# A change to a kernel

A Trainium2 kernel in raw Bass for eight cores. Each change is traced through the code before it is run; then its result is given, and at the end why.

## The inputs

From the reference program:

~~~python
kernel_name = 'mk_macaron_d1_jaxref_4096_92d49c'
def setup_inputs(seed: int = 0):
    np.random.seed(seed)
    _w = jnp.asarray
    def _L0_attn_setup():
        import jax, jax.numpy as jnp
        import numpy as np
        BH = 32
        BW = 32
        key = jax.random.key(seed)
        k1, k2, k3, k4 = jax.random.split(key, 4)
        B, S, K, N = (2, 2048, 4096, 4096)
        data = jax.random.normal(k1, (B, S, K), dtype=jnp.float32)
        weight = jax.random.normal(k2, (N, K), dtype=jnp.float32) * 0.02
        bias = jax.random.normal(k3, (N,), dtype=jnp.float32) * 0.02
        Nb, Kb = (N // BH, K // BW)
        block_on = jax.random.uniform(k4, (Nb, Kb)) < 0.3
        mask = jnp.repeat(jnp.repeat(block_on, BH, axis=0), BW, axis=1).astype(jnp.int32)
        return {'data': data, 'mask': mask, 'weight': weight, 'bias': bias}
    _L0_attn_in = _L0_attn_setup()
    def _L0_ffn_setup():
        import jax, jax.numpy as jnp
        import numpy as np
        HIDDEN = 4096
        INTER = 11008
        B, S = (4, 2048)
        def _qlinear(x, w_int8, scale):
            w = w_int8.astype(jnp.float32) * scale[:, None]
            return jnp.einsum('bsh,oh->bso', x, w)
        key = jax.random.key(seed)
        kx, kg, ku, kd, ksg, ksu, ksd = jax.random.split(key, 7)
        x = jax.random.normal(kx, (B, S, HIDDEN), dtype=jnp.float32)
        w_gate = jax.random.randint(kg, (INTER, HIDDEN), -128, 128, dtype=jnp.int32).astype(jnp.int8)
        w_up = jax.random.randint(ku, (INTER, HIDDEN), -128, 128, dtype=jnp.int32).astype(jnp.int8)
        w_down = jax.random.randint(kd, (HIDDEN, INTER), -128, 128, dtype=jnp.int32).astype(jnp.int8)
        s_gate = jax.random.uniform(ksg, (INTER,), dtype=jnp.float32, minval=0.5, maxval=1.5) * 0.01
        s_up = jax.random.uniform(ksu, (INTER,), dtype=jnp.float32, minval=0.5, maxval=1.5) * 0.01
        s_down = jax.random.uniform(ksd, (HIDDEN,), dtype=jnp.float32, minval=0.5, maxval=1.5) * 0.01
        return {'x': x, 'w_gate': w_gate, 's_gate': s_gate, 'w_up': w_up, 's_up': s_up, 'w_down': w_down, 's_down': s_down}
    _L0_ffn_in = _L0_ffn_setup()
    _d = {
        "L0_attn_data": _L0_attn_in["data"],
        "L0_attn_mask": _L0_attn_in["mask"],
        "L0_attn_weight": _L0_attn_in["weight"],
        "L0_attn_bias": _L0_attn_in["bias"],
        "L0_ffn_w_gate": _L0_ffn_in["w_gate"],
        "L0_ffn_s_gate": _L0_ffn_in["s_gate"],
        "L0_ffn_w_up": _L0_ffn_in["w_up"],
        "L0_ffn_s_up": _L0_ffn_in["s_up"],
        "L0_ffn_w_down": _L0_ffn_in["w_down"],
        "L0_ffn_s_down": _L0_ffn_in["s_down"],
    }
    _x0 = _d["L0_attn_data"]
    _d["L0_attn_data"] = jax.random.normal(jax.random.fold_in(jax.random.key(seed), 1), (2, 4096, 4096), dtype=_x0.dtype)
    del _x0
    return _d
~~~

## The kernel

This version passes the check below. Parts that the changes do not touch are left out, as marked.

~~~python
import contextlib
import numpy as np
import concourse.bass as bass
import concourse.mybir as mybir
from concourse.bass_utils import run_bass_kernel_spmd
F32 = mybir.dt.float32
F16 = mybir.dt.float16
BF16 = mybir.dt.bfloat16
I8 = mybir.dt.int8
I32 = mybir.dt.int32
U8 = mybir.dt.uint8
ALU = mybir.AluOpType
AF = mybir.ActivationFunctionType
AX = mybir.AxisListType
NCORE = 8
D = 4096
TOK = 1024
TH = 512
NP = 43
NQ = 16
# ... lines 21 to 27 stand in the diff
NL = 6
JP1, JP6, JP5, JP2, JP7, JP3, JP4 = range(7)
BANK_OF = {JP4: 0, JP1: 0, JP2: 0, JP6: 1, JP7: 1, JP5: 2, JP3: 2}
OPENS = (JP4, JP1, JP6, JP5)
ORD_STD = (JP4, JP1, JP6, JP5, JP7, JP2, JP3)
ORD_LATE = (JP1, JP2, JP6, JP5, JP7, JP3, JP4)
XREG = 16384
PLACE = (0, 2, 3, 4, 5, 6, 1)
WOFF = 7 * XREG
WPAR = 7 * 4096
TOFF = WOFF + 2 * WPAR
# ... lines 39 to 43 left out
        self.k, self.kind, self.idx, self.grp = k, kind, idx, grp
# ... lines 45 to 49 left out
        self.f, self.kind, self.idx, self.chunk, self.n = f, kind, idx, chunk, n
        self.mode = mode
        self.order = ORD_LATE if mode == "late" else ORD_STD
        self.units = []
        self.first = self.last = False
        self.stats = kind == "d" and f == 0 and chunk == len(CHUNKS) - 1
        self.gp = f * NP + idx if kind == "gu" else None
        self.gs = f * (NP - 1) + idx - 1 if kind == "gu" else None
# ... lines 58 to 60 left out
    groups = []
# ... lines 62 to 66 left out
        for c, (p0, p1) in enumerate(CHUNKS):
# ... lines 68 to 81 left out
def build_nc():
    nc = bass.Bass("TRN2", target_bir_lowering=False)
    x_in = nc.dram_tensor("x", [TOK, D], F32, kind="ExternalInput").ap()
    xt_in = nc.dram_tensor("xt", [32, 2, 128, TH], F32, kind="ExternalInput").ap()
    wg = nc.dram_tensor("wg", [NP, 4, 128, 2048], I8, kind="ExternalInput").ap()
    wu = nc.dram_tensor("wu", [NP, 4, 128, 2048], I8, kind="ExternalInput").ap()
    wd = [nc.dram_tensor(f"wd{c}", [NQ, 4, 128, (p1 - p0) * 128], I8,
                         kind="ExternalInput").ap()
          for c, (p0, p1) in enumerate(CHUNKS)]
    wa = nc.dram_tensor("wa", [32, 128, 4096], F32, kind="ExternalInput").ap()
    mask = nc.dram_tensor("mask", [D, D], I32, kind="ExternalInput").ap()
    sgv_d = nc.dram_tensor("sgv", [128, 86], F32, kind="ExternalInput").ap()
    suv_d = nc.dram_tensor("suv", [128, 86], F32, kind="ExternalInput").ap()
    sdv_d = nc.dram_tensor("sdv", [128, 32], F32, kind="ExternalInput").ap()
    bia_d = nc.dram_tensor("bia", [128, 32], F32, kind="ExternalInput").ap()
    idf_d = nc.dram_tensor("idf", [128, 128], F32, kind="ExternalInput").ap()
    idh_d = nc.dram_tensor("idh", [128, 128], F16, kind="ExternalInput").ap()
    onef_d = nc.dram_tensor("onef", [128, 128], F32, kind="ExternalInput").ap()
    ind4_d = nc.dram_tensor("ind4", [128, 4], F32, kind="ExternalInput").ap()
    rbuf = nc.dram_tensor("rbuf", [32, 2, 128, TH], F32).ap()
# ... lines 102 to 107 stand in the diff
    arena_h = arena.__enter__()
    base = nc.lookup_mloc(arena_h).addr
    def sb(name, shape, dtype, off):
        return nc.alloc_sbuf_tensor_at(name, shape, dtype, offset=base + off)
    def wslot(par, s):
        return WOFF + par * WPAR + s * 4096
# ... lines 114 to 118 left out
    S1C, S4C, S5C, U2, U3 = [
        [sb(f"{n}{r}", [128, TH], F32, TOFF + r * 10240 + i * 2048) for r in range(2)]
        for i, n in enumerate(("S1C", "S4C", "S5C", "U2_", "U3_"))]
    HT = sb("HT", [128, 8 * TH], F16, TOFF + 20480)
# ... lines 123 to 136 stand in the diff
          3: [sb(f"RLB{i}", [128, 2 * TH], F32, wslot(p, s))
              for i, (p, s) in enumerate(((0, 1), (0, 2), (1, 1), (1, 2)))]}
# ... lines 139 to 142 left out
    AWOFF = [PLACE[2] * XREG + 8192, PLACE[4] * XREG, PLACE[4] * XREG + 8192,
             PLACE[1] * XREG, PLACE[1] * XREG + 8192, PLACE[2] * XREG,
# ... lines 145 to 154 stand in the diff
        co[0] += nbytes
        return t
    SGV = const("SGV", [128, 86], F32, 352)
    SUV = const("SUV", [128, 86], F32, 352)
    SDV = const("SDV", [128, 32], F32, 128)
    BIA = const("BIA", [128, 32], F32, 128)
    IDF = const("IDF", [128, 128], F32, 512)
    IDH = const("IDH", [128, 128], F16, 256)
    ONEF = const("ONEF", [128, 128], F32, 512)
    IND4 = const("IND4", [128, 4], F32, 32)
# ... lines 165 to 168 left out
    SD1 = const("SD1", [128, 8], F32, 32)
    RS1 = const("RS1", [128, 8], F32, 32)
    NB1 = const("NB1", [128, 8], F32, 32)
    SMX = const("SMX", [128, 2], F32, 32)
    SRW = const("SRW", [1, 2], F32, 32)
    SBC = const("SBC", [128, 2], F32, 32)
    SAL = const("SAL", [128, 2], F32, 32)
    assert co[0] <= 209216
    def region(r):
        return XALL[:, PLACE[r] * 8192:(PLACE[r] + 1) * 8192]
# ... lines 179 to 183 left out
    groups = make_groups()
    NG = len(groups)
    PERF = NG // 2
    units = [u for g in groups for u in g.units]
    KF = len(units) // 2
# ... lines 189 to 205 left out
    NSEQ = 8 * 48
# ... lines 207 to 212 left out
    EV = ([(nt, h) for h in range(2) for nt in range(NF)]
          + [(nt, h) for nt in range(NF, NAT - NL) for h in range(2)]
          + [(nt, h) for h in range(2) for nt in range(NAT - NL, NAT)])
    EVI = {e: i for i, e in enumerate(EV)}
    EL0, EL1 = 64 - 2 * NL, 64 - NL
    def abank(nt, h):
# ... lines 219 to 232 stand in the diff
    PERG = 7
# ... lines 234 to 236 left out
        lo = PERG * (g.idx - 2)
        return list(range(lo, min(lo + PERG, 256)))
    st = contextlib.ExitStack()
    with st:
        PS = [st.enter_context(nc.psum_tensor(f"PS{i}", [128, 512], F32))
              for i in range(8)]
        def sem(name):
            return st.enter_context(nc.semaphore(name))
        c_init = sem("c_init")
# ... lines 246 to 249 left out
        h_ld = [sem(f"h_ld{r}") for r in range(7)]
        m_ld = sem("m_ld")
        b_ld = sem("b_ld")
# ... lines 253 to 268 stand in the diff
        pe_tr = sem("pe_tr")
        pe_msk = sem("pe_msk")
        pe_stat = sem("pe_stat")
        pe_at = [sem(f"pe_at{h}") for h in range(2)]
# ... lines 273 to 280 left out
        ac_sq = sem("ac_sq")
        ac_msq = sem("ac_msq")
        ac_mean = sem("ac_mean")
        ac_std = sem("ac_std")
# ... lines 285 to 290 stand in the diff
        dv_t2 = sem("dv_t2")
        dv_t3 = sem("dv_t3")
        dv_t4 = sem("dv_t4")
        dv_s = [sem(f"dv_s{i}") for i in range(4)]
# ... lines 295 to 303 left out
        dv_as = sem("dv_as")
# ... lines 305 to 314 left out
        dv_at = sem("dv_at")
        block = st.enter_context(nc.Block())
        XORDER = [(i // 4, i % 4) for i in range(8)]
        def pre_pieces(grp):
            if grp.f or grp.kind == "gu" or grp.chunk != 1 or grp.idx == 0:
# ... lines 320 to 325 stand in the diff
        def w_cnt(u):
            return 16 * (u.k // 2 + 1)
        def pool_prog(g):
# ... lines 329 to 334 left out
            def w_load(u, quad):
                n = u.n * 128
                if u.kind == "d":
                    src = wd[u.grp.chunk][u.idx]
                else:
                    src = (wg if u.kind == "g" else wu)[u.idx]
                old = u.k - 2
                if old >= 0:
                    g.wait_ge(pe_j[(JP1, JP2, JP7, JP4)[quad]], old + 1)
                    if quad == 0:
                        g.wait_ge(dv_s[2], old + 1)
                    if quad == 1:
                        g.wait_ge(dv_s[3], old + 1)
                    if quad == 3:
                        g.wait_ge(dv_s[0], old + 1)
                if u.k == KF and quad in (0, 3):
                    g.wait_ge(dv_ap, 32)
                if u.k == KF and quad in (1, 2):
                    g.wait_ge(pe_at[1], 25)
                if u.k == KF + 1 and quad == 0:
                    g.wait_ge(dv_wtm, NAT - NPRE)
                if u.k == KF + 1 and quad in (1, 2):
                    g.wait_ge(pe_at[1], 27)
                g.dma_start(w_slot(u, quad)[:, 0:n], src[quad]).then_inc(
                    w_ld[u.par][quad], 16)
            def a_load(nt):
                if nt < NAW:
# ... lines 362 to 375 stand in the diff
                        a_load(nt)
                else:
                    g.wait_ge(x_ld[2], 16)
                plain_load(f, 1)
# ... lines 380 to 396 stand in the diff
                if i >= 3:
# ... lines 398 to 418 left out
            def r_load(s):
                if s % 192 >= NRT:
                    sy.wait_ge(r_st[s % NRT], 16 * (s // NRT))
                    if 128 <= s - NRT < 192:
                        sy.wait_ge(ac_sq, s - NRT - 127)
                        sy.wait_ge(dv_as, s - NRT - 127)
                dk, h = r_tile(s)
                src = xt_in if s < 64 else rbuf
                sy.dma_start(RT[s % NRT][:], src[dk][h]).then_inc(r_ld[s % NRT], 16)
# ... lines 428 to 432 left out
            def ln_load(ln, i):
                s = LNB[ln] * 32 + i
                h, dk = i // 16, 2 * (i % 16)
                if i >= 4:
                    sy.wait_ge(dv_ap, s - 3)
                elif ln == 2:
                    sy.wait_ge(pe_j[(JP4, JP1, JP6, JP5)[i]], KF - 1)
                    sy.wait_ge(dv_s[(0, 2, 3, 1)[i]], KF - 1)
                elif i == 2:
                    sy.wait_ge(dv_wtm, NAT - NPRE)
                elif i == 3:
                    sy.wait_ge(pe_at[1], 26)
                for d in (dk, dk + 1):
                    if ln == 2:
# ... lines 447 to 471 stand in the diff
                    nxt = gs[gi + 1] if gi + 1 < len(gs) else None
                    if grp.kind == "gu":
# ... lines 474 to 476 left out
                        continue
# ... lines 478 to 484 stand in the diff
                            sy.wait_ge(dv_bmt, 1)
                            sy.dma_start(bmd, BMT[:]).then_inc(b_st, 16)
# ... lines 487 to 513 stand in the diff
                src = bass.AP(bmd.tensor, bmd.offset + sub * 128,
                              [[0, 32], [512, 32], [1, 128]])
# ... lines 516 to 538 stand in the diff
                ln_load(2, 3)
# ... lines 540 to 572 stand in the diff
            while i < 32:
                ln_load(3, i)
                i += 1
            ffn(1)
            for i in range(NRT):
# ... lines 578 to 591 stand in the diff
                    if gq == 2:
# ... lines 593 to 618 left out
            def bank_free(u, j):
# ... lines 620 to 637 left out
                elif v.kind == "u":
                    t.wait_ge(dv_h, 4 * v.grp.gp + HCNT["std"][0])
                else:
                    t.wait_ge(dv_r, 8 * v.grp.dn + 5 + v.role)
            def product(u, j):
# ... lines 643 to 649 stand in the diff
                        bank_free(u, 0)
                    else:
                        t.wait_ge(dv_t4, g.f + 1)
                        if u.kind == "g":
                            t.wait_ge(ac_sg[0], g.gs + 1)
# ... lines 655 to 708 left out
            def attend(nt, h, lo, hi):
                for kk in range(lo, hi):
                    ins = t.matmul(PS[abank(nt, h)][:],
                                   AW[nt % NAW][:, kk * 128:(kk + 1) * 128],
                                   xtile(kk, h), start=kk == 0, stop=kk == 31,
# ... lines 714 to 721 stand in the diff
# ... lines 722 to 747 left out
            for h in range(2):
                for nt in range(NAT - NL, NAT):
                    t.wait_ge(dv_wtm, nt - NPRE + 1)
                    t.wait_ge(dv_at, aprev[nt, h] + 1)
                    attend(nt, h, 0, 16)
                    if h == 1 and nt == NAT - NL:
                        stat(3, 0)
# ... lines 755 to 762 stand in the diff
                    if h == 0 and i == 12:
                        stat(3, 1)
# ... lines 765 to 781 stand in the diff
                             AF.Sqrt).then_inc(ac_sd, 1)
# ... lines 783 to 801 left out
# ... lines 802 to 809 stand in the diff
            def square(s_, src, dst):
                if s_ % 64 >= 2:
                    s.wait_ge(dv_aq, s_ - 1)
                s.activation(dst, src, AF.Square).then_inc(ac_sq, 1)
# ... lines 814 to 826 left out
            def late(grp):
# ... lines 828 to 843 left out
# ... lines 844 to 852 stand in the diff
                    else:
                        s.wait_ge(dv_r, 8 * prev.dn + 3)
# ... lines 855 to 869 stand in the diff
                for u in grp.units:
                    if prev.kind == "gu":
                        s.wait_ge(dv_h, 4 * prev.gp + HCNT[prev.mode][5])
                    else:
                        s.wait_ge(dv_r, 8 * prev.dn + 4)
# ... lines 875 to 905 stand in the diff
# ... lines 906 to 909 left out
            def ffn(f):
                gs = groups[f * PERF:(f + 1) * PERF]
                for x in range(4):
# ... lines 913 to 919 stand in the diff
# ... lines 920 to 931 left out
# ... lines 932 to 969 stand in the diff
# ... lines 970 to 983 left out
# ... lines 984 to 991 stand in the diff
                    v.wait_ge(pe_tr, 4 * (i - 1))
# ... lines 993 to 998 stand in the diff
                n = u.n * 128
                w = WSL[u.par]
                if u.k >= 2:
                    v.wait_ge(pe_j[JP5], u.k - 1)
                    v.wait_ge(pe_j[JP6], u.k - 1)
# ... lines 1004 to 1129 left out
            def add_sum(ln, n, h, first, src, ready, cnt):
                acc = {2: AC2, 3: AC3}[ln][0][h]
                v.wait_ge(ready, cnt)
                if first:
                    v.tensor_scalar_mul(acc[:], src[:], 1.0).then_inc(dv_as, 1)
                else:
                    v.wait_ge(dv_as, n)
                    v.tensor_tensor(acc[:], src[:], acc[:], ALU.add).then_inc(dv_as, 1)
            def add_sq(ln, n, h, first, src):
# ... lines 1139 to 1142 left out
                else:
                    v.wait_ge(dv_aq, n)
                    v.tensor_tensor(acc[:], src[:], acc[:], ALU.add).then_inc(dv_aq, 1)
            def down_sq(grp, t):
                n = 8 * grp.dn + t - 128
                add_sq(2, n, RTILES[t][2], n < 2, PS[6 + t % 2])
# ... lines 1149 to 1155 stand in the diff
                            mask_piece(todo.pop(0))
                sums_b(ua)
                sums_b(ub)
                mask_due(1)
# ... lines 1160 to 1172 stand in the diff
                    c22(ua)
# ... lines 1174 to 1190 left out
                for u in grp.units:
# ... lines 1192 to 1197 left out
                    c22(u)
# ... lines 1199 to 1206 stand in the diff
                r_add(ub, 5)
# ... lines 1208 to 1215 left out
                if grp.stats and grp.last:
# ... lines 1217 to 1235 stand in the diff
                u2(ua)
# ... lines 1237 to 1282 left out
            def wtm(nt):
                v.wait_ge(a_ld[nt % NAW], 16 * (nt // NAW + (nt % NAW >= NPRE)))
                if nt == NPRE:
                    v.wait_ge(b_ld, 16)
                w, b = AW[nt % NAW][:], BMEP[:]
                blocks = bass.AP(w.tensor, w.offset, [w.ap[0], [128, 32], [32, 4], [1, 32]])
                v.tensor_tensor(
                    blocks, blocks,
                    bass.AP(b.tensor, b.offset + nt * 4,
                            [b.ap[0], [128, 32], [1, 4], [0, 32]]),
# ... lines 1293 to 1306 stand in the diff
            def x_all(r):
                return region(r)[:, 0:8192]
# ... lines 1309 to 1355 left out
            for i in range(32):
# ... lines 1357 to 1361 left out
                if i == 7:
# ... lines 1363 to 1378 stand in the diff
                    wtm(nt + 3)
# ... lines 1380 to 1425 left out
    wa = np.ascontiguousarray(np.asarray(L0_attn_weight, dtype=np.float32)
                              .reshape(32, 128, 32, 128).transpose(0, 3, 2, 1)
                              ).reshape(32, 128, D)
# ... lines 1429 to 1459 left out
~~~

## The check

Each version is built for the chip and then run in the instruction-level simulator with its race detector on. The run must end, and the outputs must be finite and agree with the reference within bounds. A version can fail by a data race, a semaphore race, a deadlock, NaN or inf, wrong values, a read of memory that it has not written, or a refusal by the build. The simulator fills memory that was never written with NaN and refuses most reads of bytes that still belong to an earlier tile. The race detector takes semaphore waits and drains, with what follows from them, as order. Queue order serves between TensorE's matmuls and transposes, except in the row-tile case below; on another engine it does not order a compute instruction's write after an earlier compute instruction's read, whatever the distance. It also counts as data races, when nothing orders them, two engines on one PSUM bank and 32-partition quadrant, reads included; two matmuls from different row tiles of one tiling mode into one bank and quadrant; and two Pool instructions in which different Q7 cores both read or both write the same 16 partitions, the cores being counted from each operand's start partition. A wait on an engine's compute instruction covers its earlier compute instructions. Most reads of SBUF or PSUM bytes last written under another tensor's name are refused, padding included.

## Change 1, to the kernel above

~~~diff
--- before.py
+++ after.py
@@ -21,7 +21,8 @@
 CHUNKS = [(0, 15), (15, 29), (29, 43)]
 EPS = 1e-5
 NAT = 32
-NRT = 5
+NRT = 6
+NATT = 10
 NPRE = 7
 NAW = 9
 NF = 6
@@ -102,6 +103,7 @@
     hsp = nc.dram_tensor("hsp", [7, 128, NP * TH], F16).ap()
     bmd = nc.dram_tensor("bmd", [128, 128], BF16).ap()
     bmx = nc.dram_tensor("bmx", [128, D], BF16).ap()
+    bmc = nc.dram_tensor("bmc", [128, 1024], BF16).ap()
     awm = nc.dram_tensor("awm", [NPRE, 128, D], BF16).ap()
     out_d = nc.dram_tensor("out", [32, 2, 128, TH], F32, kind="ExternalOutput").ap()
     arena = nc.sbuf_tensor("ARENA", [128, 209216], U8)
@@ -123,14 +125,16 @@
     SG0 = sb("SG0", [128, TH], F32, TOFF + 28672)
     MSK = sb("MSK", [128, 512], I32, TOFF + 30720)
     RT = [sb(f"RT{i}", [128, TH], F32, TOFF + 20480 + 2048 * i) for i in range(NRT)]
-    TAIL = [PLACE[r] * XREG + 14 * 1024 for r in (0, 3, 5)]
-    AC2 = [[sb(f"AC2_{i}{h}", [128, TH], F32, (TAIL + [TOFF + 30720])[2 * i + h])
+    AC2 = [[sb(f"AC2_{i}{h}", [128, TH], F32,
+               PLACE[(0, 3, 5, 6)[2 * i + h]] * XREG + 14 * 1024)
             for h in range(2)] for i in range(2)]
     AC3 = [[sb(f"AC3_{i}{h}", [128, TH], F32, TOFF + 24576 + (2 * i + h) * 2048)
             for h in range(2)] for i in range(2)]
     MEAN = [sb(f"MEAN{h}", [128, TH], F32, TOFF + 4096 * h) for h in range(2)]
     RSTD = [sb(f"RSTD{h}", [128, TH], F32, TOFF + 4096 * h + 2048) for h in range(2)]
-    AT = [sb(f"AT{i}", [128, TH], F32, TOFF + 8192 + 2048 * i) for i in range(8)]
+    AT = [sb(f"AT{i}", [128, TH], F32,
+             TOFF + 8192 + 2048 * i if i < 8 else wslot(1, 6) + 2048 * (i - 8))
+          for i in range(NATT)]
     SQA = [sb(f"SQA{i}", [128, TH], F32, wslot(0, 5) + 2048 * i) for i in range(2)]
     RL = {2: [sb(f"RLA{i}", [128, 2 * TH], F32, wslot(0, s))
               for i, s in enumerate((6, 0, 1, 2))],
@@ -145,10 +149,9 @@
              wslot(0, 3), wslot(1, 2), wslot(1, 4)]
     AW = [sb(f"AW{i}", [128, D], BF16, AWOFF[i]) for i in range(NAW)]
     BMEP = sb("BMEP", [128, D], BF16, wslot(1, 0))
-    BMQ = [sb(f"BMQ{i}", [128, 1024], BF16, PLACE[r] * XREG + 14336)
-           for i, r in enumerate((0, 3, 5, 6))]
+    BMC = sb("BMC", [128, 1024], BF16, PLACE[0] * XREG + 14336)
     AP = [sb(f"AP{i}", [128, 1024], BF16, PLACE[r] * XREG + 14336)
-          for i, r in enumerate((1, 2, 4))]
+          for i, r in enumerate((1, 2, 4, 6))]
     co = [COFF]
     def const(name, shape, dtype, nbytes):
         t = sb(name, shape, dtype, co[0])
@@ -219,14 +222,14 @@
         if nt < NF:
             return (nt + 6 * h) % 8
         if nt >= NAT - NL:
-            return 4 * h + (nt - NAT + NL) % 4
-        return 2 * (nt % 2) + h
+            return 4 * (1 - h) + (nt - NAT + NL) % 4
+        return (4 + 2 * (nt - NF)) % 8 + h
     aprev = {}
     held = {}
     for i, e in enumerate(EV):
         aprev[e] = held.get(abank(*e))
         held[abank(*e)] = i
-    STATB = {2: ((0, 3), (6, 7)), 3: ((0, 1), (2, 3))}
+    STATB = {2: ((0, 3), (6, 7)), 3: ((4, 5), (2, 3))}
     LNB = {2: 0, 3: 1}
     ADONE = {2: (62, 64), 3: (64 + EL1, 128)}
     PLB = ((4, 5, 6, 7), (0, 1, 2, 3))
@@ -253,16 +256,16 @@
         a_ld = [sem(f"a_ld{i}") for i in range(NAW)]
         aw_ld = [sem(f"aw_ld{i}") for i in range(NPRE)]
         bq_ld = sem("bq_ld")
-        ap_ld = [sem(f"ap_ld{i}") for i in range(3)]
+        ap_ld = [sem(f"ap_ld{i}") for i in range(4)]
         r_ld = [sem(f"r_ld{i}") for i in range(NRT)]
         l_ld = [sem(f"l_ld{i}") for i in range(4)]
-        at_ld = [sem(f"at_ld{i}") for i in range(8)]
+        at_ld = [sem(f"at_ld{i}") for i in range(NATT)]
         r_st = [sem(f"r_st{i}") for i in range(NRT)]
-        at_st = [sem(f"at_st{i}") for i in range(8)]
+        at_st = [sem(f"at_st{i}") for i in range(NATT)]
         h_st = sem("h_st")
         b_st = sem("b_st")
         bx_st = sem("bx_st")
-        ap_st = [sem(f"ap_st{i}") for i in range(3)]
+        ap_st = [sem(f"ap_st{i}") for i in range(4)]
         pe_j = [sem(f"pe_j{j}") for j in range(7)]
         pe_pl = sem("pe_pl")
         pe_scl = sem("pe_scl")
@@ -285,6 +288,7 @@
         dv_scl = sem("dv_scl")
         dv_st6 = sem("dv_st6")
         dv_eps = sem("dv_eps")
+        dv_rs1 = sem("dv_rs1")
         dv_nb = sem("dv_nb")
         dv_t2a = sem("dv_t2a")
         dv_t1 = sem("dv_t1")
@@ -320,6 +324,8 @@
                 return []
             lo = 4 * (grp.idx - 1)
             return list(range(lo, lo + 4))
+        def at_cnt(e):
+            return 16 * (e // NATT + 1)
         K0 = groups[NP + NQ // 2 - 1].units[1].k
         def w_slot(u, quad):
             return WSL[u.par][(JP1, JP2, JP7, JP4)[quad]]
@@ -362,14 +368,33 @@
                     g.wait_ge(pe_j[(JP2, JP3)[nt - NPRE]], KF)
                 else:
                     g.wait_ge(pe_at[1], nt - NAW + 1)
+                    g.wait_ge(pe_at[0], nt - 3)
                 g.dma_start(AW[nt % NAW][:], wa[nt]).then_inc(a_ld[nt % NAW], 16)
             def piece_load(p):
-                if p < 3:
-                    g.wait_ge(pe_j[(JP6, JP5, JP7)[p]], K0 + 1)
+                if p < 4:
+                    g.wait_ge(pe_j[(JP6, JP5, JP7, JP4)[p]], K0 + 1)
                 else:
-                    g.wait_ge(ap_st[p % 3], 16 * (p // 3))
-                g.dma_start(AP[p % 3][:], wa[p // 4][:, (p % 4) * 1024:(p % 4 + 1) * 1024]
-                            ).then_inc(ap_ld[p % 3], 16)
+                    g.wait_ge(ap_st[p % 4], 16 * (p // 4))
+                g.dma_start(AP[p % 4][:], wa[p // 4][:, (p % 4) * 1024:(p % 4 + 1) * 1024]
+                            ).then_inc(ap_ld[p % 4], 16)
+            def h_load(grp, i):
+                p0, p1 = CHUNKS[grp.chunk]
+                n = p1 - p0
+                j, q = ORD_STD[i // 4], i % 4
+                lo, hi = n * q // 4, n * (q + 1) // 4
+                if q == 0:
+                    g.wait_ge(pe_j[j], grp.units[0].k)
+                if i == 0:
+                    g.wait_ge(h_st, 16 * (grp.f * NP + p1))
+                g.dma_start(region(j)[:, lo * TH:hi * TH],
+                            hsp[j][:, (p0 + lo) * TH:(p0 + hi) * TH]).then_inc(h_ld[j], 16)
+            due = [max(2 * (i // 4) + 1, 1 + i * 4 // 5) for i in range(28)]
+            def paced(grp, x, u):
+                for i in range(28):
+                    if due[i] == x:
+                        if i % 4:
+                            g.wait_ge(pe_j[ORD_STD[x % 14 // 2]], u.k + 1)
+                        h_load(grp, i)
             for f in range(2):
                 if f == 1:
                     for nt in range(NPRE, NAT):
@@ -380,17 +405,31 @@
                 plain_load(f, 0)
                 if f == 0:
                     g.wait_ge(x_ld[1], 48)
-                for grp in groups[f * PERF:(f + 1) * PERF]:
-                    todo = pre_pieces(grp)
-                    for quad in ((0, 1, 2, 3) if grp.mode == "late" else (3, 0, 2, 1)):
-                        for u in grp.units:
-                            w_load(u, quad)
-                        if todo:
-                            piece_load(todo.pop(0))
+                gs = groups[f * PERF:(f + 1) * PERF]
+                for gi, grp in enumerate(gs):
+                    if not grp.units:
+                        continue
+                    if grp.mode == "late":
+                        for quad in range(4):
+                            for u in grp.units:
+                                w_load(u, quad)
+                        continue
+                    for x in range(14):
+                        j, r = ORD_STD[x // 2], x % 2
+                        if j in (JP4, JP1, JP7, JP2):
+                            w_load(grp.units[r], {JP4: 3, JP1: 0, JP7: 2, JP2: 1}[j])
+                        if grp.first:
+                            paced(grp, x, gs[gi - 1].units[r])
+                        elif gs[gi - 1].first:
+                            paced(gs[gi - 1], 14 + x, gs[gi - 1].units[r])
+                    for p in pre_pieces(grp):
+                        piece_load(p)
         block.gpsimd(pool_prog)
         def sync_prog(sy):
             sy.dma_start(XIN[0][:, 0:2048], x_in[0:128, 0:2048]).then_inc(x_half, 16)
             sy.dma_start(XIN[0][:, 2048:4096], x_in[0:128, 2048:4096]).then_inc(x_ld[0], 16)
+            for dst, src in ((IDH, idh_d), (IDF, idf_d), (ONEF, onef_d)):
+                sy.dma_start(dst[:], src).then_inc(c_init, 16)
             for i, (h, tb) in enumerate(XORDER):
                 if i == 0:
                     continue
@@ -447,25 +486,25 @@
                         q = r_seq[d, h]
                         sy.wait_ge(r_st[q % NRT], 16 * (q // NRT + 1))
                     else:
-                        sy.wait_ge(at_st[2 * (d % 4) + h], 16 * (d // 4 + 1))
+                        e = EVI[d, h]
+                        sy.wait_ge(at_st[e % NATT], at_cnt(e))
                 r = rbuf[dk][h]
                 b = RL[ln][i % 4][:]
                 sy.dma_start(
                     bass.AP(b.tensor, b.offset, [b.ap[0], [TH, 2], [1, TH]]),
                     bass.AP(r.tensor, r.offset, [[TH, 128], [2 * 128 * TH, 2], [1, TH]])
                 ).then_inc(l_ld[i % 4], 16)
-            def at_load(nt, h):
-                if nt >= 4:
-                    e = EVI[nt - 4, h]
-                    sy.wait_ge(at_st[2 * (nt % 4) + h], 16 * (nt // 4))
-                    sy.wait_ge(dv_as, 64 + e + 1)
-                    sy.wait_ge(ac_sq, 64 + e + 1)
-                sy.dma_start(AT[2 * (nt % 4) + h][:], rbuf[nt][h]).then_inc(
-                    at_ld[2 * (nt % 4) + h], 16)
-            def at_store(nt, h):
-                sy.wait_ge(dv_at, EVI[nt, h] + 1)
-                sy.dma_start(rbuf[nt][h], AT[2 * (nt % 4) + h][:]).then_inc(
-                    at_st[2 * (nt % 4) + h], 16)
+            def at_load(e):
+                nt, h = EV[e]
+                if e >= NATT:
+                    sy.wait_ge(at_st[e % NATT], 16 * (e // NATT))
+                    sy.wait_ge(dv_as, 64 + e - NATT + 1)
+                    sy.wait_ge(ac_sq, 64 + e - NATT + 1)
+                sy.dma_start(AT[e % NATT][:], rbuf[nt][h]).then_inc(at_ld[e % NATT], 16)
+            def at_store(e):
+                nt, h = EV[e]
+                sy.wait_ge(dv_at, e + 1)
+                sy.dma_start(rbuf[nt][h], AT[e % NATT][:]).then_inc(at_st[e % NATT], 16)
             def ffn(f):
                 gs = groups[f * PERF:(f + 1) * PERF]
                 for gi, grp in enumerate(gs):
@@ -478,7 +517,7 @@
                     s0 = 8 * grp.dn
                     if grp.first and grp.chunk == 0:
                         sy.wait_ge(h_st, 16 * NP * (f + 1))
-                        for s in range(s0, s0 + 3):
+                        for s in range(s0, s0 + 5):
                             r_load(s)
                     if f == 0 and grp.chunk == 0:
                         if grp.idx == 1:
@@ -487,27 +526,21 @@
                         if 2 <= grp.idx < 6:
                             block_rows(grp.idx - 2)
                     if f == 0 and grp.chunk == 1 and grp.idx == 0:
-                        mask_quarters()
-                    todo = pre_pieces(grp)
+                        mask_first()
+                    for p in pre_pieces(grp):
+                        piece_store(p)
                     end = s0 + 8 if nxt is None else NSEQ
                     if nxt is None and f == 0:
                         before_attention()
                     for t in range(8):
                         s = s0 + t
-                        if todo and t in (0, 4):
-                            piece_store(todo.pop(0))
-                            if t == 0:
-                                piece_store(todo.pop(0))
-                        if nxt is None and f == 0 and t == 4:
-                            sy.wait_ge(pe_j[JP2], KF - 1)
-                            sy.wait_ge(dv_s[3], KF)
-                            aw_load(6)
-                            sy.dma_start(BMEP[:], bmx).then_inc(b_ld, 16)
+                        if nxt is None and f == 0 and t == 3:
+                            sy.wait_ge(pe_j[JP7], KF)
+                            aw_load(1)
+                            aw_load(2)
                         r_store(s)
-                        if s + 3 < end:
-                            r_load(s + 3)
-                    if todo:
-                        piece_store(todo.pop(0))
+                        if s + 5 < end:
+                            r_load(s + 5)
             def block_rows(sub):
                 if sub == 0:
                     sy.wait_ge(b_st, 16)
@@ -516,23 +549,26 @@
                 d = bmx[sub * 32:(sub + 1) * 32]
                 sy.dma_start(bass.AP(d.tensor, d.offset, [[D, 32], [128, 32], [1, 128]]),
                              src).then_inc(bx_st, 16)
-            def mask_quarters():
-                sy.wait_ge(bx_st, 64)
-                for q, j in enumerate((JP1, JP2, JP3, JP4)):
-                    sy.wait_ge(pe_j[j], K0 + 1)
-                    sy.dma_start(BMQ[q][:], bmx[:, q * 1024:(q + 1) * 1024]).then_inc(
-                        bq_ld, 16)
+                src = bass.AP(bmd.tensor, bmd.offset + sub * 128,
+                              [[0, 32], [512, 32], [1, 32]])
+                d = bmc[sub * 32:(sub + 1) * 32]
+                sy.dma_start(bass.AP(d.tensor, d.offset, [[1024, 32], [32, 32], [1, 32]]),
+                             src).then_inc(bx_st, 16)
+            def mask_first():
+                sy.wait_ge(bx_st, 128)
+                sy.wait_ge(pe_j[JP1], K0 + 1)
+                sy.dma_start(BMC[:], bmc).then_inc(bq_ld, 16)
             def piece_store(p):
                 sy.wait_ge(dv_am, p + 1)
                 sy.dma_start(awm[p // 4][:, (p % 4) * 1024:(p % 4 + 1) * 1024],
-                             AP[p % 3][:]).then_inc(ap_st[p % 3], 16)
+                             AP[p % 4][:]).then_inc(ap_st[p % 4], 16)
             def aw_load(nt):
                 sy.dma_start(AW[nt][:], awm[nt]).then_inc(aw_ld[nt], 16)
             def before_attention():
                 for i in range(3):
                     ln_load(2, i)
-                for i in range(3):
-                    sy.wait_ge(ap_st[i], 16 * len(range(i, 4 * NPRE, 3)))
+                for i in range(4):
+                    sy.wait_ge(ap_st[i], 16 * NPRE)
                 sy.wait_ge(pe_j[JP6], KF)
                 aw_load(3)
                 aw_load(4)
@@ -540,33 +576,35 @@
                 sy.wait_ge(pe_j[JP5], KF)
                 aw_load(5)
                 aw_load(0)
-                sy.wait_ge(pe_j[JP7], KF)
-                aw_load(1)
-                aw_load(2)
             ffn(0)
-            for i in range(4, 12):
+            for i in range(4, 8):
+                ln_load(2, i)
+            sy.wait_ge(pe_j[JP2], KF - 1)
+            sy.wait_ge(dv_s[3], KF)
+            aw_load(6)
+            for i in range(8, 12):
                 ln_load(2, i)
             for i in range(NRT):
                 sy.wait_ge(r_st[i], 16 * len(range(i, 192, NRT)))
             sy.wait_ge(dv_as, 64)
             sy.wait_ge(ac_sq, 64)
-            for nt in range(4):
-                for h in range(2):
-                    at_load(nt, h)
-            for i in range(12, 32):
+            for e in range(NATT):
+                at_load(e)
+            for i in range(12, 18):
                 ln_load(2, i)
-            for e, (nt, h) in enumerate(EV[:EL1]):
+            sy.dma_start(BMEP[:], bmx).then_inc(b_ld, 16)
+            for i in range(18, 32):
+                ln_load(2, i)
+            for e in range(EL1):
                 if e == EL0:
                     for i in range(4):
                         ln_load(3, i)
-                at_store(nt, h)
-                if e >= 2 and EV[e - 2][0] + 4 < NAT:
-                    at_load(EV[e - 2][0] + 4, EV[e - 2][1])
+                at_store(e)
+                if e >= 2 and e + NATT - 2 < 64:
+                    at_load(e + NATT - 2)
             i = 4
             for e in range(EL1, 64):
-                at_store(*EV[e])
-                if e >= EL1 + 1 and EV[e - 1][0] + 4 < NAT:
-                    at_load(EV[e - 1][0] + 4, EV[e - 1][1])
+                at_store(e)
                 for _ in range(2):
                     ln_load(3, i)
                     i += 1
@@ -578,14 +616,16 @@
                 sy.wait_ge(r_st[i], 16 * len(range(i, NSEQ, NRT)))
         block.sync(sync_prog)
         def pe_prog(t):
-            t.wait_ge(c_init, 16 * 8)
-            t.wait_ge(dv_scl, 2)
-            t.matmul(PS[7][0:1, 0:128], SMX[:, 0:1], IDF[:], start=True, stop=True)
-            t.matmul(PS[7][0:1, 128:256], SMX[:, 1:2], IDF[:], start=True,
-                     stop=True).then_inc(pe_scl, 1)
-            t.wait_ge(dv_scl, 4)
-            t.matmul(PS[6][:, 0:2], ONEF[0:1, :], SRW[:], start=True, stop=True).then_inc(
-                pe_scl, 1)
+            def scales(i):
+                if i == 0:
+                    t.wait_ge(dv_scl, 2)
+                    t.matmul(PS[7][0:1, 0:128], SMX[:, 0:1], IDF[:], start=True, stop=True)
+                    t.matmul(PS[7][0:1, 128:256], SMX[:, 1:2], IDF[:], start=True,
+                             stop=True).then_inc(pe_scl, 1)
+                else:
+                    t.wait_ge(dv_scl, 4)
+                    t.matmul(PS[6][:, 0:2], ONEF[0:1, :], SRW[:], start=True,
+                             stop=True).then_inc(pe_scl, 1)
             def transposes(i):
                 t.wait_ge(ac_nrm, i + 1)
                 for gq in range(4):
@@ -643,7 +683,7 @@
                 g = u.grp
                 late = g.mode == "late"
                 if g.first:
-                    t.wait_ge(h_ld[j], 16 * (len(CHUNKS) * g.f + g.chunk + 1))
+                    t.wait_ge(h_ld[j], 64 * (len(CHUNKS) * g.f + g.chunk + 1))
                 if j == JP4:
                     t.wait_ge(w_ld[u.par][3], w_cnt(u))
                     if not late:
@@ -714,8 +754,12 @@
                                    skip_group_check=True)
                     if kk == 31:
                         ins.then_inc(pe_at[h], 1)
+            t.wait_ge(c_init, 16 * 8)
             for i in range(4):
                 transposes(i)
+                if i < 2:
+                    scales(i)
+            t.wait_ge(dv_scl, 7)
             t.wait_ge(ac_xt, 16)
             for r in range(2):
                 t.wait_ge(wp_ld[r], 64)
@@ -755,8 +799,8 @@
                     attend(nt, h, 16, 32)
             for r in range(2):
                 t.wait_ge(wp_ld[r], 128)
-            t.wait_ge(dv_at, 64)
             for h in range(2):
+                t.wait_ge(dv_at, (EL1, 64)[h])
                 for i in range(16):
                     t.wait_ge(dv_ap, 32 + 16 * h + i + 1)
                     plain(h, 2 * i, 2 * i + 2)
@@ -765,17 +809,9 @@
             strassen(1)
         block.tensor(pe_prog)
         def act_prog(s):
-            for dst, src in ((IDH, idh_d), (SGV, sgv_d), (SUV, suv_d), (IDF, idf_d),
-                             (ONEF, onef_d), (SDV, sdv_d), (BIA, bia_d), (IND4, ind4_d)):
+            for dst, src in ((SGV, sgv_d), (SUV, suv_d), (SDV, sdv_d), (BIA, bia_d),
+                             (IND4, ind4_d)):
                 s.dma_start(dst[:], src).then_inc(c_init, 16)
-            def h_load(grp, j):
-                c = 0 if grp.kind == "gu" else grp.chunk + 1
-                p0, p1 = CHUNKS[c]
-                s.wait_ge(pe_j[j], grp.units[1].k + 1)
-                if j == ORD_STD[0]:
-                    s.wait_ge(h_st, 16 * (grp.f * NP + p1))
-                s.dma_start(region(j)[:, 0:(p1 - p0) * TH],
-                            hsp[j][:, p0 * TH:p1 * TH]).then_inc(h_ld[j], 16)
             def norm(i):
                 s.wait_ge(dv_eps, i + 1)
                 s.activation(SD1[:, i:i + 1], MV[:, 2 * i + 1:2 * i + 2],
@@ -802,8 +838,8 @@
             def plain_silu(f, x):
                 s.wait_ge(pe_pl, 8 * f + 4 * (x // 2) + x % 2 + 1)
                 if f == 1 and x == 0:
-                    for i in range(8):
-                        s.wait_ge(at_st[i], 16 * 8)
+                    for i in range(NATT):
+                        s.wait_ge(at_st[i], 16 * len(range(i, 64, NATT)))
                 col = (x % 2) * NP
                 s.activation(SGP[x][:], PS[PLB[x // 2][x % 2]][:], AF.Silu,
                              scale=SGV[:, col:col + 1]).then_inc(ac_pl, 1)
@@ -844,9 +880,8 @@
                 silu(ua, 1, U2[0], U2[0])
                 s.wait_ge(dv_c21, ua.k + 1)
                 silu(ua, 2, S4C[0], S4C[0])
-            def std(grp, prev, nxt):
+            def std(grp, prev):
                 ua, ub = grp.units
-                change = nxt is not None and nxt.first
                 for u in grp.units:
                     if prev.kind == "gu":
                         s.wait_ge(dv_h, 4 * prev.gp + HCNT[prev.mode][3])
@@ -855,15 +890,11 @@
                     s.wait_ge(pe_j[JP4], u.k + 1)
                     s.activation(S4C[u.role][:], PS[grp.banks[u.role][0]][:],
                                  AF.Copy).then_inc(ac_s4, 1)
-                if change:
-                    h_load(grp, JP4)
                 for u in grp.units:
                     s.wait_ge(dv_u3, u.k - 1)
                     s.wait_ge(pe_j[JP1], u.k + 1)
                     s.activation(S1C[u.role][:], PS[grp.banks[u.role][0]][:],
                                  AF.Copy).then_inc(ac_s1, 1)
-                if change:
-                    h_load(grp, JP1)
                 if prev.stats:
                     for i in (6, 7):
                         down_square(prev, i)
@@ -875,31 +906,21 @@
                     s.wait_ge(pe_j[JP5], u.k + 1)
                     s.activation(S5C[u.role][:], PS[grp.banks[u.role][2]][:],
                                  AF.Copy).then_inc(ac_s5, 1)
-                if change:
-                    h_load(grp, JP6)
-                    h_load(grp, JP5)
                 if grp.kind == "gu":
                     s.wait_ge(dv_c21, ua.k + 1)
                     silu(ua, 2, S4C[0], S4C[0])
                     s.wait_ge(dv_c22, ua.k + 1)
                     silu(ua, 3, S5C[0], S5C[0])
-                if change:
-                    h_load(grp, JP7)
-                if grp.kind == "gu":
                     s.wait_ge(dv_h, 4 * prev.gp + HCNT[prev.mode][0])
                     s.wait_ge(pe_j[JP2], ua.k + 1)
                     silu(ua, 0, SG0, PS[grp.banks[0][0]])
-                if change:
-                    h_load(grp, JP2)
-                if grp.kind == "gu":
                     s.wait_ge(dv_c12, ua.k + 1)
                     silu(ua, 1, U2[0], U2[0])
-                if change:
-                    h_load(grp, JP3)
                 if grp.stats:
                     for i in range(6):
                         down_square(grp, i)
                     if grp.last:
+                        s.activation(SD1[:, 0:1], SD1[:, 0:1], AF.Sqrt)
                         down_square(grp, 6)
                         ln_std(2, 0)
                         down_square(grp, 7)
@@ -913,7 +934,7 @@
                     plain_silu(f, x)
                 late(gs[1])
                 for i in range(2, len(gs)):
-                    std(gs[i], gs[i - 1], gs[i + 1] if i + 1 < len(gs) else None)
+                    std(gs[i], gs[i - 1])
             norm(0)
             norm(1)
             to_regions(0)
@@ -932,38 +953,42 @@
             to_regions(7)
             ffn(0)
             ln_std(2, 1)
-            for e, (nt, h) in enumerate(EV):
+            for e in range(64):
                 if e == EL1:
                     ln_std(3, 0)
                 s.wait_ge(dv_at, e + 1)
-                square(64 + e, AT[2 * (nt % 4) + h][:], SQA[e % 2][:])
+                square(64 + e, AT[e % NATT][:], SQA[e % 2][:])
             ln_std(3, 1)
             ffn(1)
         block.scalar(act_prog)
         def dve_prog(v):
-            v.wait_ge(c_init, 16 * 8)
-            v.tensor_reduce(SMX[:, 0:1], SGV[:], AX.X, ALU.max,
-                            apply_absolute_value=True).then_inc(dv_scl, 1)
-            v.tensor_reduce(SMX[:, 1:2], SUV[:], AX.X, ALU.max,
-                            apply_absolute_value=True).then_inc(dv_scl, 1)
-            v.wait_ge(pe_scl, 1)
-            v.tensor_reduce(SRW[0:1, 0:1], PS[7][0:1, 0:128], AX.X,
-                            ALU.max).then_inc(dv_scl, 1)
-            v.tensor_reduce(SRW[0:1, 1:2], PS[7][0:1, 128:256], AX.X,
-                            ALU.max).then_inc(dv_scl, 1)
-            v.wait_ge(pe_scl, 2)
-            v.tensor_scalar(SBC[:], PS[6][:, 0:2], 1.0001 * D, 1e-10, ALU.mult,
-                            ALU.max).then_inc(dv_scl, 1)
-            v.wait_ge(dv_scl, 5)
-            v.tensor_tensor(SAL[:, 0:1], SBC[:, 0:1], SBC[:, 1:2],
-                            ALU.mult).then_inc(dv_scl, 1)
-            v.wait_ge(dv_scl, 6)
-            v.reciprocal(SAL[:, 1:2], SAL[:, 0:1]).then_inc(dv_scl, 1)
-            v.wait_ge(dv_scl, 7)
-            v.tensor_scalar(SUV[:], SUV[:], SAL[:, 1:2], 2.0 ** -25, ALU.mult,
-                            ALU.mult).then_inc(dv_scl, 1)
-            v.tensor_scalar(SDV[:], SDV[:], SAL[:, 0:1], 2.0 ** 24, ALU.mult,
-                            ALU.mult).then_inc(dv_scl, 1)
+            def scales(i):
+                if i == 0:
+                    v.wait_ge(c_init, 16 * 8)
+                    v.tensor_reduce(SMX[:, 0:1], SGV[:], AX.X, ALU.max,
+                                    apply_absolute_value=True).then_inc(dv_scl, 1)
+                    v.tensor_reduce(SMX[:, 1:2], SUV[:], AX.X, ALU.max,
+                                    apply_absolute_value=True).then_inc(dv_scl, 1)
+                elif i == 1:
+                    v.wait_ge(pe_scl, 1)
+                    v.tensor_reduce(SRW[0:1, 0:1], PS[7][0:1, 0:128], AX.X,
+                                    ALU.max).then_inc(dv_scl, 1)
+                    v.tensor_reduce(SRW[0:1, 1:2], PS[7][0:1, 128:256], AX.X,
+                                    ALU.max).then_inc(dv_scl, 1)
+                elif i == 2:
+                    v.wait_ge(pe_scl, 2)
+                    v.tensor_scalar(SBC[:], PS[6][:, 0:2], 1.0001 * D, 1e-10, ALU.mult,
+                                    ALU.max).then_inc(dv_scl, 1)
+                    v.wait_ge(dv_scl, 5)
+                    v.tensor_tensor(SAL[:, 0:1], SBC[:, 0:1], SBC[:, 1:2],
+                                    ALU.mult).then_inc(dv_scl, 1)
+                    v.wait_ge(dv_scl, 6)
+                    v.reciprocal(SAL[:, 1:2], SAL[:, 0:1]).then_inc(dv_scl, 1)
+                    v.wait_ge(dv_scl, 7)
+                    v.tensor_scalar(SUV[:], SUV[:], SAL[:, 1:2], 2.0 ** -25, ALU.mult,
+                                    ALU.mult).then_inc(dv_scl, 1)
+                    v.tensor_scalar(SDV[:], SDV[:], SAL[:, 0:1], 2.0 ** 24, ALU.mult,
+                                    ALU.mult).then_inc(dv_scl, 1)
             for i in range(8):
                 m = slice(2 * i, 2 * i + 1)
                 e = slice(2 * i + 1, 2 * i + 2)
@@ -984,8 +1009,8 @@
                 v.wait_ge(dv_st6, 2 * i + 2)
                 v.tensor_scalar_add(MV[:, e], MV[:, e], EPS).then_inc(dv_eps, 1)
                 v.wait_ge(ac_sd, i + 1)
-                v.reciprocal(RS1[:, c], SD1[:, c]).then_inc(dv_scl, 1)
-                v.wait_ge(dv_scl, 9 + i + 1)
+                v.reciprocal(RS1[:, c], SD1[:, c]).then_inc(dv_rs1, 1)
+                v.wait_ge(dv_rs1, i + 1)
                 v.tensor_scalar(NB1[:, c], MV[:, m], RS1[:, c], -1.0, ALU.mult,
                                 ALU.mult).then_inc(dv_nb, 1)
                 if i >= 2:
@@ -993,6 +1018,7 @@
                 v.tensor_scalar(XNH[i % 2][:, 2048:4096], XIN[i % 3][:, 2048:4096],
                                 MV[:, m], RS1[:, c], ALU.subtract, ALU.mult).then_inc(
                                     dv_nrm, 1)
+                scales(i)
             main(v)
         def main(v):
             def sums_a(u):
@@ -1149,7 +1175,6 @@
             def std(grp, prev, nxt):
                 ua, ub = grp.units
                 todo = pieces(grp)
-                ahead = pre_pieces(grp)
                 def mask_due(n):
                     for _ in range(n):
                         if todo:
@@ -1160,13 +1185,11 @@
                 if prev.stats:
                     down_sq(prev, 6)
                     down_sq(prev, 7)
-                if ahead:
-                    mask_ahead(ahead.pop(0))
                 u2(ua)
                 u2(ub)
                 mask_due(1)
-                if ahead:
-                    mask_ahead(ahead.pop(0))
+                for p in pre_pieces(grp):
+                    mask_ahead(p)
                 if grp.kind == "gu":
                     u3(ua)
                     c21(ua)
@@ -1199,8 +1222,6 @@
                     r_add(u, t + 1)
                     if grp.stats:
                         down_sq(grp, t)
-                if ahead:
-                    mask_ahead(ahead.pop(0))
                 r_add(ua, 4)
                 if grp.stats:
                     down_sq(grp, 3)
@@ -1217,19 +1238,17 @@
                     return
                 c12(ub)
                 r_add(ub, 7)
-                if ahead:
-                    mask_ahead(ahead.pop(0))
             def mask_ahead(p):
                 nt, q = p // 4, p % 4
-                v.wait_ge(ap_ld[p % 3], 16 * (p // 3 + 1))
-                if p < 4:
-                    v.wait_ge(bq_ld, 64)
-                w, b = AP[p % 3][:], BMQ[q][:]
+                v.wait_ge(ap_ld[p % 4], 16 * (p // 4 + 1))
+                if p == 0:
+                    v.wait_ge(bq_ld, 16)
+                w, b = AP[p % 4][:], BMC[:]
                 blocks = bass.AP(w.tensor, w.offset, [w.ap[0], [128, 8], [32, 4], [1, 32]])
                 v.tensor_tensor(
                     blocks, blocks,
-                    bass.AP(b.tensor, b.offset + nt * 4,
-                            [b.ap[0], [128, 8], [1, 4], [0, 32]]),
+                    bass.AP(b.tensor, b.offset + q * 256 + nt * 4,
+                            [b.ap[0], [32, 8], [1, 4], [0, 32]]),
                     ALU.mult).then_inc(dv_am, 1)
             def late(grp, nxt):
                 ua, ub = grp.units
@@ -1293,14 +1312,14 @@
                     ALU.mult).then_inc(dv_wtm, 1)
             def attended(e):
                 nt, h = EV[e]
-                at = AT[2 * (nt % 4) + h]
+                at = AT[e % NATT]
                 v.wait_ge(pe_at[h], nt + 1)
-                v.wait_ge(at_ld[2 * (nt % 4) + h], 16 * (nt // 4 + 1))
+                v.wait_ge(at_ld[e % NATT], at_cnt(e))
                 v.scalar_tensor_tensor(at[:], PS[abank(nt, h)][:], BIA[:, nt:nt + 1],
                                        at[:], ALU.add, ALU.add).then_inc(dv_at, 1)
             def att_sum(e):
                 nt, h = EV[e]
-                add_sum(3, 64 + e, h, nt == 0, AT[2 * (nt % 4) + h], dv_at, e + 1)
+                add_sum(3, 64 + e, h, nt == 0, AT[e % NATT], dv_at, e + 1)
             def att_sq(e):
                 nt, h = EV[e]
                 add_sq(3, 64 + e, h, nt == 0, SQA[e % 2])
@@ -1363,16 +1382,16 @@
                     ln_var(2, 1)
                     ln_rstd(2, 1)
                 if i == 17:
-                    for e in range(4):
+                    for e in range(NF):
                         attended(e)
-            for e in range(4):
+            wtm(7)
+            for e in range(NF):
                 att_sum(e)
                 att_sq(e)
-            wtm(7)
-            for e in range(4, 64 - NL):
+            for e in range(NF, EL1):
                 attended(e)
                 att_sum(e)
-                if e == 8:
+                if e == NF + 4:
                     wtm(8)
                 nt, h = EV[e]
                 if e >= 2 * NF and (h == 1 or nt >= NAT - NL) and nt + 3 < NAT:
~~~

### Trace

1. Hunks in order.
- `NRT` 5→6, new `NATT = 10`: RT and AT rings.
- `bmc` DRAM tensor added.
- `AC2[1][1]` moves from TOFF+30720 to the tail of region 6; AT8/AT9 go to wslot(1,6).
- `BMQ` ×4 becomes one `BMC` in region 0's tail; `AP` gains a fourth buffer, in region 6's tail.
- `abank`, `STATB[3]`: attention banks reassigned.
- Semaphores: `ap_ld`, `ap_st` ×4, `at_ld`, `at_st` ×10, new `dv_rs1`.
- Pool: `a_load` wait, `piece_load` modulo 4, `h_load` moved from ACT and cut in quarters, paced.
- Sync: constants, AT ring by event index, r_load five ahead, piece stores at group start, `mask_first`, aw_load and BMEP order.
- PE: scales after the first transposes, `h_ld` count 64, `dv_at` wait per half.
- ACT: h_load removed, dummy Sqrt, AT indices.
- DVE: scales split over i, `dv_rs1`, mask_ahead grouped, attended over 6 events first.

2. RT5. `TOFF + 20480 + 2048*5` = TOFF+30720, the same bytes as MSK. Could a mask read still be pending? Mask pieces run with `lo = 7*(idx-2)` below 256, so they end at gate/up idx 38. RT loads begin after `sy.wait_ge(h_st, 16 * NP * (f + 1))`, and s=5 is issued only after `r_store(0)`. The first five loads cover HT and SG0; all h stores being complete implies those were consumed. AC3[1][1] shares RT5 too, but its first write follows `at_ld`, whose loads follow the waits on all `r_st`. No conflict there.

3. Scales. DVE i=0 raises dv_scl to 2; PE `scales(0)` comes after `transposes(0)` and waits 2. DVE i=1 waits pe_scl 1 and raises it to 4; PE `scales(1)` comes after `transposes(1)`. DVE i=2 waits pe_scl 2 and ends at 9. PE waits 7 before going on. The DVE wait on pe_tr at i=2 is 4, met by transposes(0). `reciprocal(RS1)` now counts on `dv_rs1` with i+1, so no count mixes with dv_scl. The PSUM banks of the transposes beside PS[6] and PS[7] stand in left-out lines; that stays undecided.

4. h_load quarters. `h_ld[j]` gets 4×16 = 64 per chunk, matching `64 * (3f + chunk + 1)`. For n=15 the cuts are 0,3,7,11,15; for n=14 they are 0,3,7,10,14. `due`: i=0→1, i=16→13, i=19→16, i=27→22. Can it deadlock? JP7's last quarter at x=16 waits on JP1 of the new group's first unit, which precedes JP7. i=27 at x=22 waits on `pe_j[JP7]` of the first unit, before JP3. The w_load at x=8 of the following group waits on JP7 of that same unit. Every wait on `pe_j` is on an earlier product. The q=0 wait `pe_j[j] >= grp.units[0].k` covers all older reads of region j, and later quarters follow it in the Pool program. Progress holds.

5. Piece pipeline. Groups of chunk 1 with idx 1..7 carry pieces 4(idx-1)..4(idx-1)+3, so 0..27. Piece 4 waits `ap_st[0] >= 16`, produced by the previous group's store at the start of its sync iteration. DVE raises dv_am in the middle of the group, before its r_adds. No cycle. BMC: `bmc` has four sub-blocks; bx_st reaches 4×2×16 = 128, matching `sy.wait_ge(bx_st, 128)`. Index `q*256 + 28 + 7*32 + 3` stays inside 1024 for q=3, nt=6 (1023).

6. AP[3] and its successor. `AP` list `(1, 2, 4, 6)`: AP[3] is at `PLACE[6] * XREG + 14336`, 2048 bytes. `AC2` list `(0, 3, 5, 6)[2 * i + h]`: i=1, h=1 gives region 6 at `14 * 1024` = 14336, 2048 bytes. They are exactly the same bytes. Question: what separates the last read of AP[3] from the first write of AC2[1][1]?
The last pieces in AP[3] are 23 and 27. Piece 27 (27%4 = 3) belongs to chunk 1 idx 7, dn=15. Its store is `sy.dma_start(awm[6][...], AP[3][:]).then_inc(ap_st[3], 16)`, a DMA reading those bytes.
The AC2 write is `down_sq(grp, t)`: `n = 8 * grp.dn + t - 128`, so at dn=16 the values n=0,1 with `n < 2` are first writes into the two h accumulators. The h=1 one lands on AC2[1][1].

7. Waits on ap_st[3]. One is Pool's `g.wait_ge(ap_st[p % 4], 16 * (p // 4))`: for p=27 it asks 96, covering pieces 3..23 only. The other is `before_attention`: `sy.wait_ge(ap_st[i], 16 * NPRE)` = 112, reached with the last group (nxt is None), at dn=23. Neither covers piece 27's store before dn=16 on DVE.
Could order come through another route? Sync issues piece_store(27) at the start of dn=15, then r_stores 120..127 and r_loads 125..132, and DVE waits on `r_ld` for s=129. That orders the issue, and the dv_am wait, not the completion of the store. The Trainium skill's DMA page says completion is not FIFO per issuing engine and that only the full completion increment shows that a DMA is done. r_load(129) itself waits on `r_st[3]`, another store. Pool's h_load into region 6 covers only 14·1024 bytes and waits on pe_j and h_st.
The four lines of add_sq that are left out are unchanged, and the earlier code had only three ap_st, none tied to an AC2 buffer. The store's read and the DVE write remain unordered.

8. The other tails. AC2[0][0] and BMC share region 0. BMC is read only by DVE, and its last read precedes dv_am=28, which sync waits on before issuing r_loads that DVE then waits on; that chain orders the write. AP[0..2] lie in regions 1, 2, 4, next written at the tail by AW loads after the ap_st waits. Only AP[3] meets an AC2 buffer.

9. AC2[1][1] against attention. `ln_var(2, 1)` runs at i == 7 of the apply loop. Which apply trip writes region 6's tail depends on `breg`, which is left out.

10. AT ring. Event e uses slot e%10, `at_cnt(e)` = 16(e//10+1). The reload of e=10 occurs at e=2's trip (2+10-2) and waits `at_st[0] >= 16`, dv_as ≥ 65, ac_sq ≥ 65. plain_silu's `len(range(i, 64, 10))` gives 7 for i<4, else 6. Consistent. LN3 loads use EVI with the same count.

11. Banks. For nt=6, (4+0)%8+h = 4,5; nt=7 gives 6,7; nt=8 gives 0,1; late h=0 uses 4..7 and h=1 uses 0..3. `aprev` is recomputed from `abank`, so the dv_at waits follow the new mapping.

12. Weighing. No hang or count mismatch surfaced. The one open fault is the store of piece 27 out of AP[3] against the first AC2[1][1] write, with no semaphore between them on any schedule. A detector that goes by order would report it even if the store is usually finished in time. The forecast is a data race in SBUF at the first stats group of chunk 2.

Verdict before the run: it fails with a data race (chance of passing: 14 in 100).

### Result

The version failed with a data race.

~~~text
RaceCondition: Single-core race (core 0)
WRITE(W1S6_57) without proper synchronization with prior op READ(AT8_105) that updates at_st8 to 96, but this WRITE only waited on at_st8 >= 80. Both are SDMA packets (numbered per (queue, engine) ring, over the whole run, in the order their producers registered them): prior is packets on HWDGE queue of SP (qSPDynamicHW) engines 0,1,2,3,4,5,6,7,8,9,10,11,12,13,14,15 (#899 on engine 0); current is packets on SWDGE queue 0 (qPoolDynamic) engines 0,1,2,3,4,5,6,7,8,9,10,11,12,13,14,15 (#688 on engine 0): different DMA queues, and nothing but a waited semaphore orders packets across queues. Remedy: [cut]
Prior Instruction I-5634 :  SP DMACopy out=[dt.float32@rbuf_set+3473408:[[512, 128], [1, 512]]] in=[dt.float32@AT8_105_set:[[512, 128], [1, 512]]] queue=qSPDynamicHW mode=Copy oob_is_err=True cce_op=AluOpType.bypass single_packet=False ant_dge_precooked=True  update:S[at_st8]+=16
Current Instruction I-1946 :  PL DMACopy out=[dt.float16@W1S6_57_set:[[2048, 128], [1, 2048]]] in=[dt.int8@wu_set+1835008:[[2048, 128], [1, 2048]]] queue=qPoolDynamic mode=Copy oob_is_err=True cce_op=AluOpType.bypass single_packet=False ant_dge_precooked=False  update:S[w_ld1_3]+=16
~~~

## Trying a fix

The current write is Pool's load of `wu`, idx 1, quarter 3, into W1S6, for unit `KF + 1`. The prior read is the sixth store out of AT8, which raises `at_st8` to 96: event 58, since 8, 18, 28, 38, 48 and 58 use that slot. The write is ordered only after 80, event 48's store. Change 1 put AT8 and AT9 into `wslot(1, 6)`, but `w_load` gained no wait for that slot. Its wait `pe_at[1]` for 27 covers only event 58's matmul, which precedes the sum and its store. AT9 has the same fault through event 59, and DVE's `att_sum` and ACT's `square` also read both buffers. The repair must wait for both stores and both readers. The `w_load` of that slot is the place, because it leaves the longer ring intact. The remedy text is cut.

~~~diff
--- before.py
+++ after.py
@@ -362,4 +362,9 @@
                 if u.k == KF + 1 and quad in (1, 2):
                     g.wait_ge(pe_at[1], 27)
+                if u.k == KF + 1 and quad == 3:
+                    g.wait_ge(at_st[8], 96)
+                    g.wait_ge(at_st[9], 96)
+                    g.wait_ge(dv_as, 124)
+                    g.wait_ge(ac_sq, 124)
                 g.dma_start(w_slot(u, quad)[:, 0:n], src[quad]).then_inc(
                     w_ld[u.par][quad], 16)
~~~

The waits cover both last stores, and 64 + 59 + 1 = 124 covers the last sum and square of slots 8 and 9. All attention weights and, by program order, both plain weight loads are issued before this load, so events 58 and 59 should not depend on it and no deadlock is expected. The counts are reached and never fall. The remaining risk is a second fault in the moved h_load, the bank mapping or a left-out line. Chance of passing: 76 in 100.

The patched version passed the check.

The pass confirms that the load of quad 3 for `KF + 1` lacked order after the last uses of AT8 and AT9. It does not show which of the four waits the check needed, and the patched version was not run on a chip. This is a cure. That load, and every Pool load queued behind it, now waits for the last uses of event 59. The moved `h_load` and the new banks passed only with the rest.

## Why change 1 failed

A buffer placed in another phase's slot is free for that phase only after its last store and its last reads by every engine. The ring's own reload waits stop at event 48 for AT8 and event 49 for AT9, because no reload of these buffers follows events 58 and 59.

Before the change the eight AT buffers ended at TOFF + 24576, outside the weight slots. `plain_silu` waited for all their stores before it wrote at f = 1, and `w_load` needed no such wait.

A chip would be exposed too: the Trainium skill's DMA page names the completion semaphore as the ordering between DMAs. A load landing early would put weights in AT8 or AT9 before the store or the sums read them (not run).

The trace in hindsight. The forecast of a data race came true, but by a wrong cause. Step 7's "The store's read and the DVE write remain unordered" is false. The store of piece 27 and the later `r_load(129)` are both on the SP queue with 128 partitions, so they share their rings, and within one ring a later packet's write comes after an earlier packet's read. That DVE waits on that load is in left-out lines, as step 7 assumed. Step 12's "with no semaphore between them on any schedule" falls with it, and so do its claims that this is the one open fault, that a detector would report it, and that the race comes at the first stats group of chunk 2. The patched version keeps that AP[3]/AC2 overlap and passed. Step 1 named `wslot(1,6)`, but no later step asked who else writes it; step 10 checked the ring's own counts. The doubts of steps 3 and 9 concern left-out lines, and the patched version's run raised neither. Step 5's "`q*256 + 28 + 7*32 + 3`" is a slip: `nt * 4` is 24 for nt = 6, so the largest index is 1019, not 1023. Its conclusion, inside 1024, holds.

To carry over. When a ring gains buffers placed in another phase's slot, list every load that next writes that slot and check that it is ordered after the last use's store and other readers, by its own waits or by what follows from other waits, not just after the ring's own reload.
